# A change to a kernel

A Trainium2 kernel in raw Bass. Each change is traced through the code before it is run; then its result is given, and at the end why.

## The inputs

From the reference program:

~~~python
kernel_name = 'mk_sandwich_d1_jaxref_r8_dd99a0'
~~~

The reference program's inputs, by name, type and shape:

~~~text
L0_attn_hidden_states: float32 [16, 512, 128]
L0_attn_Wq: float32 [128, 1024]
L0_attn_Wk: float32 [128, 256]
L0_attn_Wv: float32 [128, 256]
L0_attn_Wo: float32 [1024, 128]
L0_attn_Wg1: float32 [128, 16]
L0_attn_Wg2: float32 [16, 256]
L0_attn_bg2: float32 [256]
L0_attn_g_norm_weight: float32 [64]
L0_ffn_router_w: float32 [8, 128]
L0_ffn_router_b: float32 [8]
L0_ffn_gate_w: float32 [8, 512, 128]
L0_ffn_up_w: float32 [8, 512, 128]
L0_ffn_down_w: float32 [8, 128, 512]
~~~

## The kernel

This version passes the check below. Parts that the changes do not touch are left out, as marked.

~~~python
from contextlib import ExitStack
import numpy as np
import concourse.bass as bass
from concourse import mybir
P = 128
F32 = mybir.dt.float32
U32 = mybir.dt.uint32
I32 = mybir.dt.int32
BF16 = mybir.dt.bfloat16
ALU = mybir.AluOpType
ACT = mybir.ActivationFunctionType
LOG_EXP = "natural_log_exp_and_others"
SILU = "silu_and_others"
AX = mybir.AxisListType.X
D = 64
C = 64
HID = 128
LOW = 16
PAIRS = 2
R = 4
E = 8
FF = 512
FB = FF // P
ROWS = 256
XW = HID + 2
NORM_EPS = 1e-6
LN_EPS = 1e-5
GATE_NORMALIZER = 16.0
C_IDENT, C_MASK, C_TRI, C_IOTA, C_SCAN = 0, 128, 192, 320, 328
C_EPS_HEAD, C_EPS_LN = C_SCAN + 1024, C_SCAN + 1025
C_BASE = C_SCAN + 1026
C_ONES = C_BASE + 8
C_GOAL = C_ONES + 8
C_PAD = C_GOAL + 8
PAD_ROWS = 6
TJ = 8
C_END = C_PAD + PAD_ROWS
def build(nc, x, wq, wk, wv, wo, wg1, wg2, bg2, gnorm, rw, rb, wgate, wup, wdown, consts, out):
    S, L, _ = x.shape
    NC = L // C
    NT = L // P
    T = S * L
    CAP = T + ROWS
    TILES = 2 * T // ROWS + E
    TC = T // P // TJ
    ctx = ExitStack()
    with ctx:
        def sb(name, shape, dt=F32):
            return ctx.enter_context(nc.sbuf_tensor(name, shape, dt))
        def ps(name, shape):
            return ctx.enter_context(nc.psum_tensor(name, shape, F32))
        def sem(name):
            return ctx.enter_context(nc.semaphore(name))
        xs_dram = nc.dram_tensor("expert_rows", (E * CAP + ROWS, XW), F32).ap()
        ys_dram = nc.dram_tensor("expert_out", (2 * T + ROWS, HID), F32).ap()
        x1_dram = nc.dram_tensor("after_attention", (T, HID), F32).ap()
# ... lines 57 to 72 left out
        ident = cst[:, C_IDENT:C_IDENT + P]
# ... lines 74 to 84 left out
        arena = sb("arena", [P, TC, TJ, HID])
        flat = arena[:].rearrange("p n j h -> p (n j h)")
        def gate_view(n):
            return flat[:, n * PAIRS * L:(n + 1) * PAIRS * L].rearrange("p (a l) -> p a l", a=PAIRS)
# ... lines 89 to 110 left out
        x1n = sb("x1n", [P, 2, NT, XW])
# ... lines 112 to 115 left out
        top_f = sb("top_f", [P, NT, 8])
        pick = sb("pick", [P, 2, NT, E])
        both = sb("both", [P, NT, E], BF16)
# ... lines 119 to 122 left out
        rowi = sb("rowi", [P, 2, NT], U32)
        diff = sb("diff", [P, NT])
        ediff = sb("ediff", [P, NT])
        den = sb("den", [P, NT])
        gts = sb("gts", [P, 2, NT])
        goal = sb("goal", [P, 2, NT])
        cnt = sb("cnt", [P, E])
        cnt_i = sb("cnt_i", [P, E], I32)
        til_i = sb("til_i", [P, E], I32)
        til = sb("til", [P, E])
        cum = sb("cum", [P, E])
        cum_i = sb("cum_i", [P, E], U32)
        end_i = sb("end_i", [P, E], U32)
        xt = sb("xt", [P, 2, XW])
        tail_next = sb("tail_next", [P, 2, 2])
        tail = sb("tail", [P, 2, 2])
        xtT = sb("xtT", [P, ROWS])
        y = sb("y", [P, 2, HID])
        sil = kJ[:].rearrange("p n a j -> p (n a j)")[:, 0:FB * ROWS].rearrange("p (f n) -> p f n", f=FB)
        hT = vJ[:].rearrange("p n a j -> p (n a j)")[:, 0:FB * ROWS].rearrange("p (f n) -> p f n", f=FB)
        tst = sb("tst", [P, TJ, 6])
        tmv = sb("tmv", [P, 2, TJ, 2])
        tln = sb("tln", [P, 2, TJ])
        trs = sb("trs", [P, 2, TJ])
        toff = sb("toff", [P, 2, TJ])
        W = TJ * HID
        def pieces(*homes):
            return [home[:, k * W:(k + 1) * W] for home in homes for k in range(home.shape[1] // W)]
        ya = pieces(qT[:].rearrange("p a n r c -> p (a n r c)"), kT[:].rearrange("p a n j -> p (a n j)"),
                    S_mid[:].rearrange("p n a j -> p (n a j)"))
        yb = pieces(wgate_sb[:].rearrange("p e f -> p (e f)"), wup_sb[:].rearrange("p e f -> p (e f)"))
        pA = [ps(f"pA{n}", [P, PAIRS, R * C]) for n in range(2)]
        pO = [ps(f"pO{n}", [P, 4, P]) for n in range(2)]
        pJ = [ps(f"pJ{n}", [P, 512]) for n in range(2)]
        pT = ps("pT", [P, 512])
        pW = ps("pW", [P, 512])
        four = [pA[0][:].rearrange("p a c -> p (a c)"), pA[1][:].rearrange("p a c -> p (a c)"), pJ[0][:], pJ[1][:]]
        key_bank = [pO[0][:].rearrange("p k v -> p (k v)"), pO[1][:].rearrange("p k v -> p (k v)"), pT[:]]
        key_bank.append(key_bank[0])
        def query_turn(n):
            b = n if n < 2 else 1 + n // 2 if n % 2 else None
            return b if b is not None and b < PAIRS * R else None
        def state_turn(n):
            c = n // 2 - 1 if n % 2 == 0 and n >= 2 else None
            return c
        block = ctx.enter_context(nc.Block())
        tail_ready = sem("tail_ready")
        goal_ready = sem("goal_ready")
        copied = sem("copied")
        tail_next_ready = sem("tail_next_ready")
        tail_kept = sem("tail_kept")
        y_free = sem("y_free")
        c_in = [sem(f"c_in{n}") for n in range(TC)]
        x1_back = sem("x1_back")
        c_off = sem("c_off")
        settled = sem("settled")
        rows_free = sem("rows_free")
        vJ_zero = sem("vJ_zero")
        weights_in = sem("weights_in")
# ... lines 182 to 265 left out
        xt_ready = sem("xt_ready")
# ... lines 267 to 271 left out
        y_out = sem("y_out")
        c_sum = sem("c_sum")
        c_stat = sem("c_stat")
        c_lnv = sem("c_lnv")
        c_rstd = sem("c_rstd")
        c_norm = sem("c_norm")
        c_res = sem("c_res")
        c_out = sem("c_out")
        FIRST = 1
        def at_start(j):
            return isinstance(j, int) and j == 0
        def settle(eng):
            eng.sem_inc(settled, 1)
        xv = x.rearrange("s (t p) h -> s p t h", p=P)
        x1v = x1_dram.rearrange("(s t p) h -> s p t h", p=P, t=NT)
        def seq(v, i):
            return v[bass.ds(i, 1)].rearrange("a p t h -> p (a t) h")
        def wide(ap, *shape):
            return ap.to_broadcast(list(shape))
        WEIGHTS = [(wq_sb, wq), (wk_sb, wk), (wv_sb, wv), (wo_sb, wo), (wg1_sb, wg1), (wg2_sb, wg2),
                   (bg2_sb, bg2), (gn_sb, gnorm), (rw_sb, rw), (rb_sb, rb.to_broadcast([P, E])), (cst, consts)]
        BIG = [(wgate_sb, wgate), (wup_sb, wup), (wdown_sb, wdown)]
        @block.sync
        def _(sp):
# ... lines 296 to 329 left out
            def load_rows(first):
                sp.dma_start(xt[:], xs_dram[bass.ds(first, ROWS)].rearrange("(t p) h -> p t h", p=P))\
                  .then_inc(xt_in, 16)
            def load_tile(e, t):
                sp.wait_ge(xt_psum, FIRST + t)
                settle(sp)
                sp.wait_ge(tail_next_ready, FIRST + t)
                settle(sp)
                if e == 0:
                    load_rows(t * ROWS)
                else:
                    load_rows(nc.s_assert_within(
                        (t - ends[e - 1]) * ROWS + e * CAP, min_val=e * CAP, max_val=(e + 1) * CAP - ROWS,
                        skip_runtime_bounds_check_because="tile t of expert e lies in its own rows"))
# ... lines 344 to 348 left out
            settle(sp)
            sp.wait_ge(tail_next_ready, FIRST + total)
            settle(sp)
            load_rows(E * CAP)
            sp.wait_ge(xt_in, total * 16 + 16)
            settle(sp)
            sp.wait_ge(y_out, total * 32)
            settle(sp)
            ysum = ys_dram[0:2 * T].rearrange("(k p n m) h -> k n p (m h)", k=2, p=P, m=TJ)
            ob = out.rearrange("s l h -> (s l) h").rearrange("(p n m) h -> n p (m h)", p=P, m=TJ)
            for n in range(TC):
                sp.dma_start(ya[n], ysum[0, n]).then_inc(c_in[n], 16)
                sp.dma_start(yb[n], ysum[1, n]).then_inc(c_in[n], 16)
            for n in range(TC):
                sp.wait_ge(c_res, n + 1)
                sp.dma_start(ob[n], ya[n]).then_inc(c_out, 16)
            sp.wait_ge(c_out, TC * 16)
        @block.tensor
        def _(pe):
            mm, tr = nc.tensor.matmul, nc.tensor.transpose
            def norm_transposes(j):
                pe.wait_ge(xn_ready, j * NT + NT)
                if not at_start(j):
                    pe.wait_ge(x1nT_ready, FIRST + j - 1)
                for t in range(NT):
                    last = tr(pW[:, t * P:(t + 1) * P], xn[:, t, :], ident)
                last.then_inc(xnT_psum, 1)
            def gate_weights():
                mm(pT[:, 0:PAIRS * P], wg1_sb[:], wg2_sb[:].rearrange("k p j -> k (p j)"), start=True, stop=True)\
                    .then_inc(w12_psum, 1)
            def gate_logits(j, p, routed=False):
                if p == 0:
                    pe.wait_ge(xnT_ready, j + 1)
                elif routed:
                    pe.wait_ge(base_ready, FIRST + j - 1)
                mm(pJ[p][:], w12_sb[:, p, :], xnT[:], start=True, stop=True).then_inc(z_psum, 1)
            def project_keys(j):
                pe.wait_ge(relz_ready, j * 2 + 2)
                for p in range(PAIRS):
                    mm(pJ[p][:], wk_sb[:, p, :], xnT[:], start=True, stop=True).then_inc(k_psum, 1)
            def project_values(j):
                if not at_start(j):
                    pe.wait_ge(a_ready, j * NC)
                for g in range(NT // 2):
                    for t in range(2):
                        last = mm(pA[g][:, t, :], xnT[:, (2 * g + t) * P:(2 * g + t + 1) * P], wv_sb[:],
                                  start=True, stop=True)
                    last.then_inc(v_psum, 1)
# ... lines 397 to 428 left out
            def scores(i, c):
                pe.wait_ge(q_ready, i * 8 + 8)
                if c >= 2:
                    pe.wait_ge(a_ready, i * NC + c - 1)
                for p in range(PAIRS):
                    last = mm(pA[c % 2][:, p, :], kT[:, p, c, :],
                              qT[:, p, c, :, :].rearrange("p r c -> p (r c)"), start=True, stop=True)
                last.then_inc(a_psum, 1)
# ... lines 437 to 452 left out
            def out_transposes(i, c):
                pe.wait_ge(on_ready, i * NC + c + 1)
                if c > 0:
                    pe.wait_ge(ot_ready, i * NC + c)
                for k in range(4):
                    last = tr(pT[:, k * P:(k + 1) * P], on[:, c % 2, k, :], ident)
                last.then_inc(ot_psum, 1)
# ... lines 460 to 493 left out
            def router_transposes(i):
                pe.wait_ge(x1n_ready, FIRST + i * NT + NT)
                for t in range(NT):
                    last = tr(pW[:, t * P:(t + 1) * P], x1n[:, 0, t, 0:HID], ident)
                last.then_inc(x1nT_psum, 1)
            def logits(i):
                pe.wait_ge(x1nT_ready, FIRST + i + 1)
                for t in range(NT):
                    last = mm(pJ[1][:, t * E:(t + 1) * E], x1nT[:, t, :], rw_sb[:], start=True, stop=True)
                last.then_inc(logit_psum, 1)
            def ranks(i):
                pe.wait_ge(both_ready, i + 1)
                for t in range(NT + 1):
                    o = pJ[1][:, t * E:(t + 1) * E]
                    for u in range(min(t, NT)):
                        last = mm(o, ones[:], both[:, u, :], start=(u == 0), stop=(t == NT and u == NT - 1))
                    if t < NT:
                        last = mm(o, tri[:], both[:, t, :], start=(t == 0), stop=True)
                last.then_inc(rank_psum, 1)
# ... lines 513 to 523 left out
            def turn(i, routed):
                chunks(i, True, routed)
                project_keys(i + 1)
                out_transposes(i, NC - 1)
                project_values(i + 1)
                key_transposes(i + 1)
                merge_heads(i, NT - 1, True)
                project_queries_and_states(i + 1)
# ... lines 532 to 541 left out
            def rows_transposed(t):
                pe.wait_ge(xt_in, t * 16 + 16)
                for k in range(2):
                    last = tr(pT[:, k * P:(k + 1) * P], xt[:, k, 0:HID], ident)
                last.then_inc(xt_psum, 1)
            pe.wait_ge(tail_in, 16 * len(BIG))
            pe.wait_ge(counts_ready, 1)
# ... lines 549 to 553 left out
            for e in range(E):
                with pe.Fori(0 if e == 0 else ends[e - 1], ends[e]) as t:
                    pe.wait_ge(xt_ready, t + 1)
                    for f in range(FB):
                        pe.wait_ge(h_ready, FIRST + t * FB)
                        mm(bank[f][:, 0:ROWS], wgate_sb[:, e, f * P:(f + 1) * P], xtT[:], start=True, stop=True)
                        mm(bank[f][:, ROWS:2 * ROWS], wup_sb[:, e, f * P:(f + 1) * P], xtT[:],
                           start=True, stop=True).then_inc(up_psum, 1)
                    rows_transposed(t + 1)
                    pe.wait_ge(y_ready, FIRST + t * 2)
                    for f in range(FB):
                        pe.wait_ge(h_ready, FIRST + t * FB + f + 1)
                        for k in range(2):
                            last = mm(ybank[k], hT[:, f, k * P:(k + 1) * P], wdown_sb[:, e, f, :],
                                      start=(f == 0), stop=(f == FB - 1))
                    last.then_inc(y_psum, 1)
            for n in range(TC):
                pe.wait_ge(c_in[n], 32)
                if n == 0:
                    pe.wait_ge(h_ready, FIRST + ends[E - 1] * FB)
                    pe.wait_ge(y_ready, FIRST + ends[E - 1] * 2)
                elif n >= 2:
                    pe.wait_ge(c_norm, (n - 1) * TJ)
                for half in range(2):
                    cols = slice(half * W // 2, half * W // 2 + W // 2)
                    mm(bank[n % 2 * 2 + half], ident, ya[n][:, cols], start=True, stop=False)
                    last = mm(bank[n % 2 * 2 + half], ident, yb[n][:, cols], start=False, stop=True)
                last.then_inc(c_sum, 1)
        @block.scalar
        def _(act):
            a = nc.scalar.activation
            def eps(col):
                return cst[:, col:col + 1]
            def norm_rstd(j):
                act.wait_ge(xn_stat, j * 2 * NT + 2 * NT)
                a(lnv[:, 0, :], mv[:, 0, :, 1], ACT.Ln, bias=eps(C_EPS_LN)).then_inc(xn_lnv, 1)
                act.wait_ge(xn_lnv, j + 1)
                a(rstd[:, 0, :], lnv[:, 0, :], ACT.Exp, scale=-0.5).then_inc(xn_rstd, 1)
            def norm_T(j):
                act.wait_ge(xnT_psum, j + 1)
                a(xnT[:], pW[:], ACT.Copy).then_inc(xnT_ready, 1)
            def gates(j, p):
                if not at_start(j):
                    act.wait_ge(run_ready, j * 2 - 1 + p)
                act.wait_ge(z_psum, j * 2 + p + 1)
                a(absz[:, p, :], pJ[p][:], ACT.Abs, bias=bg2_sb[:, p:p + 1]).then_inc(absz_ready, 1)
                a(relz[:, p, :], pJ[p][:], ACT.Relu, scale=-1.0, bias=nbg2_sb[:, p:p + 1])\
                    .then_inc(relz_ready, 1)
            def gate_logs(j, p):
                act.wait_ge(absz_ready, j * 2 + p + 1)
                a(absz[:, p, :], absz[:, p, :], ACT.Exp, scale=-1.0).then_inc(ez_ready, 1)
                act.wait_ge(ez_ready, j * 2 + p + 1)
                a(absz[:, p, :], absz[:, p, :], ACT.Ln, bias=1.0).then_inc(lz_ready, 1)
            def decays(j, p):
                act.wait_ge(rel_ready, j * 2 + p + 1)
                a(shrink[:, p, :], rel[:, p, :], ACT.Exp, scale=1.0 / GATE_NORMALIZER).then_inc(decay_ready, 1)
                a(grow[:, p, :], rel[:, p, :], ACT.Exp, scale=-1.0 / GATE_NORMALIZER).then_inc(decay_ready, 1)
            def steps_of(j):
                act.wait_ge(steplog_ready, j + 1)
                a(step[:, :, 0:NC - 1], step_log[:, :, 0:NC - 1], ACT.Exp,
                  scale=-1.0 / GATE_NORMALIZER).then_inc(step_ready, 1)
            def values(j):
                for g in range(NT // 2):
                    act.wait_ge(v_psum, j * 2 + g + 1)
                    tiles = vJ[:, 4 * g:4 * g + 4, :, :].rearrange("p (t o) q d -> p t o q d", o=2)
                    for odd in range(2):
                        came = slice(odd * C, odd * C + C)
                        for half in range(2):
                            goes = slice(half * D, half * D + D)
                            a(tiles[goes, :, odd, :, half * D:half * D + D],
                              pA[g][came, :, :].rearrange("p t (q h d) -> p t q h d", h=2, d=D)[:, :, :, half, :],
                              ACT.Copy).then_inc(v_ready, 1)
            def keys(j):
                for g in range(NC // 2):
                    act.wait_ge(kJ_psum, j * 4 + g + 1)
                    n = min(2, NC - 1 - 2 * g)
                    a(kJ[:, 2 * g:2 * g + n, :, :].rearrange("p c q j -> p (c q j)"), key_bank[g][:, 0:n * 2 * P],
                      ACT.Copy).then_inc(kJ_ready, 1)
            def head_norm(i, c):
                act.wait_ge(o_psum, i * NC + c + 1)
                a(sq[:, c % 2, :], pO[c % 2][:].rearrange("p k v -> p (k v)"), ACT.Square)\
                    .then_inc(sq_ready, 1)
                if c > 0:
                    out_T(i, c - 1)
                act.wait_ge(ss_ready, i * NC + c + 1)
                a(lnss[:, c % 2, :], ss[:, c % 2, :], ACT.Ln, scale=1.0 / D, bias=eps(C_EPS_HEAD))\
                    .then_inc(lnss_ready, 1)
                act.wait_ge(lnss_ready, i * NC + c + 1)
                a(rs[:, c % 2, :], lnss[:, c % 2, :], ACT.Exp, scale=-0.5).then_inc(rs_ready, 1)
            def out_T(i, c):
                act.wait_ge(ot_psum, i * NC + c + 1)
                a(oT[:, (c // 2) % 2, :, c % 2, :], pT[:].rearrange("p (b c) -> p b c", c=C), ACT.Copy,
                  scale=gn_sb[:, 0:1]).then_inc(ot_ready, 1)
            def merged_rstd(i, t):
                act.wait_ge(w_stat, (i * NT + t) * 2 + 2)
                a(lnv[:, 1, t:t + 1], mv[:, 1, t, 1:2], ACT.Ln, bias=eps(C_EPS_LN)).then_inc(w_lnv, 1)
                act.wait_ge(w_lnv, i * NT + t + 1)
                a(rstd[:, 1, t:t + 1], lnv[:, 1, t:t + 1], ACT.Exp, scale=-0.5).then_inc(w_rstd, 1)
# ... lines 652 to 675 left out
            def router_rstd(i):
                act.wait_ge(r_aggr, i * NT + NT)
                a(lnv[:, 2, :], mv[:, 2, :, 1], ACT.Ln, bias=eps(C_EPS_LN)).then_inc(r_lnv, 1)
                act.wait_ge(r_lnv, i + 1)
                a(rstd[:, 2, :], lnv[:, 2, :], ACT.Exp, scale=-0.5).then_inc(r_rstd, 1)
            def router_T(i):
                act.wait_ge(x1nT_psum, i + 1)
                a(x1nT[:].rearrange("p t j -> p (t j)"), pW[:], ACT.Copy).then_inc(x1nT_ready, 1)
# ... lines 684 to 697 left out
            def turn(i, routed):
                chunks(i, True, routed)
                out_T(i, NC - 1)
                values(i + 1)
                keys(i + 1)
                merged_rstd(i, NT - 1)
# ... lines 704 to 720 left out
            act.wait_ge(xt_psum, FIRST + 1)
            a(xtT[:], pT[:, 0:ROWS], ACT.Copy).then_inc(xt_ready, 1)
            def tile(t):
                for f in range(FB):
                    act.wait_ge(up_psum, t * FB + f + 1)
                    act.wait_ge(h_ready, FIRST + t * FB)
                    a(sil[:, f, :], bank[f][:, 0:ROWS], ACT.Silu).then_inc(silu_ready, 1)
                act.wait_ge(xt_psum, FIRST + t + 2)
                a(xtT[:], pT[:, 0:ROWS], ACT.Copy).then_inc(xt_ready, 1)
                act.wait_ge(y_psum, FIRST + t + 1)
                act.wait_ge(y_free, FIRST + t)
                act.wait_ge(tail_kept, FIRST + t + 1)
                for k in range(2):
                    a(y[:, k, :], pO[k][:, 0, :], ACT.Copy, scale=tail[:, k, 0:1]).then_inc(y_ready, 1)
            x1b = x1_dram.rearrange("(p n j) h -> n p j h", p=P, j=TJ)
            act.wait_ge(x1_out, FIRST + 16 * S)
            for n in range(TC):
                tile(n)
                act.dma_start(arena[:, n, :, :], x1b[n]).then_inc(x1_back, 16)
            with act.Fori(TC, total) as t:
                tile(t)
            act.preload_act_table_set(LOG_EXP)
            for n in range(TC):
                act.wait_ge(c_stat, (n + 1) * 2 * TJ)
                a(tln[:, n % 2, :], tmv[:, n % 2, :, 1], ACT.Ln, bias=eps(C_EPS_LN)).then_inc(c_lnv, 1)
                act.wait_ge(c_lnv, n + 1)
                a(trs[:, n % 2, :], tln[:, n % 2, :], ACT.Exp, scale=-0.5).then_inc(c_rstd, 1)
                act.wait_ge(c_off, n + 1)
                for j in range(TJ):
                    a(ya[n][:, j * HID:(j + 1) * HID], bank[n % 2 * 2 + j // NT][:, j % NT * HID:(j % NT + 1) * HID],
                      ACT.Identity, scale=trs[:, n % 2, j:j + 1], bias=toff[:, n % 2, j:j + 1]).then_inc(c_norm, 1)
        @block.vector
        def _(dve):
            v = nc.vector
            def norm_stats(j):
                dve.wait_ge(xa_in, j * 16 + 16)
                for t in range(NT):
                    v.bn_stats(st[:, 0, t, :], xa[:, t, :]).then_inc(xn_stat, 1)
                dve.wait_ge(xn_stat, j * 2 * NT + NT)
                settle(dve)
                for t in range(NT):
                    v.bn_aggr(mv[:, 0, t, :], st[:, 0, t, :]).then_inc(xn_stat, 1)
            def norm_apply(j):
                dve.wait_ge(xn_rstd, j + 1)
                for t in range(NT):
                    v.tensor_scalar(xn[:, t, :], xa[:, t, :], mv[:, 0, t, 0:1], rstd[:, 0, t:t + 1],
                                    ALU.subtract, ALU.mult).then_inc(xn_ready, 1)
            def gate_sums(j, p):
                dve.wait_ge(lz_ready, j * 2 + p + 1)
                dve.wait_ge(relz_ready, j * 2 + p + 1)
                v.tensor_tensor(relz[:, p, :], relz[:, p, :], absz[:, p, :], ALU.add).then_inc(gate_ready, 1)
                dve.wait_ge(gate_ready, j * 2 + p + 1)
                v.tensor_tensor_scan(run[:, p, :], in_chunk[:, 0:L], relz[:, p, :], 0.0, ALU.mult, ALU.add)\
                    .then_inc(run_ready, 1)
            def gate_relative(j, p):
                dve.wait_ge(run_ready, j * 2 + p + 1)
                mid = C // 2 - 1
                r3 = run[:, p, :].rearrange("p (n c) -> p n c", c=C)
                v.tensor_tensor(rel[:, p, :].rearrange("p (n c) -> p n c", c=C), r3,
                                wide(r3[:, :, mid:mid + 1], P, NC, C), ALU.subtract).then_inc(rel_ready, 1)
            def gate_steps(j):
                dve.wait_ge(rel_ready, j * 2 + 2)
                mid = C // 2 - 1
                rn = run[:].rearrange("p a (n c) -> p a n c", c=C)
                ln = rel[:].rearrange("p a (n c) -> p a n c", c=C)
                v.tensor_tensor(step_log[:, :, 0:NC - 1], ln[:, :, 0:NC - 1, C - 1], rn[:, :, 1:NC, mid], ALU.add)\
                    .then_inc(steplog_ready, 1)
            def keys(j):
                for p in range(PAIRS):
                    dve.wait_ge(decay_ready, j * 4 + 2 * p + 1)
                    dve.wait_ge(k_psum, j * 2 + p + 1)
                    for half in range(2):
                        rows = slice(half * D, half * D + D)
                        v.scalar_tensor_tensor(
                            out=kT[rows, p, :, half * C:half * C + C],
                            in0=pJ[p][rows, :].rearrange("p (n c) -> p n c", c=C), scalar=0.0,
                            in1=shrink[rows, p, :].rearrange("p (n c) -> p n c", c=C),
                            op0=ALU.max, op1=ALU.mult).then_inc(k_ready, 1)
            def query(j, b):
                dve.wait_ge(decay_ready, j * 4 + 4)
                dve.wait_ge(q_psum, j * 8 + b + 1)
                v.scalar_tensor_tensor(
                    out=qT[:, b // R, :, b % R, :], in0=four[b % 4].rearrange("p (n c) -> p n c", c=C),
                    scalar=0.0, in1=grow[:, b // R, :].rearrange("p (n c) -> p n c", c=C),
                    op0=ALU.max, op1=ALU.mult).then_inc(q_ready, 1)
# ... lines 806 to 819 left out
            def queries_and_states(j, merging):
                for n in range(2 * PAIRS * R):
                    if query_turn(n) is not None:
                        query(j, query_turn(n))
                    if state_turn(n) is not None:
                        state(j, state_turn(n))
                    if n == 1 and merging is not None:
                        merged(merging, NT - 1)
            def mask(i, c):
                dve.wait_ge(a_psum, i * NC + c + 1)
                v.tensor_tensor(
                    aT[:, c % 2, :, :].rearrange("p a (r c) -> p (a r) c", c=C),
                    pA[c % 2][:].rearrange("p a (r c) -> p (a r) c", c=C),
                    wide(causal.unsqueeze(1), P, PAIRS * R, C), ALU.mult).then_inc(a_ready, 1)
            def head_norm(i, c):
                if c + 1 < NC:
                    mask(i, c + 1)
                dve.wait_ge(sq_ready, i * NC + c + 1)
                v.tensor_reduce(ss[:, c % 2, :], sq[:, c % 2, :].rearrange("p (n d) -> p n d", d=D), AX, ALU.add)\
                    .then_inc(ss_ready, 1)
                dve.wait_ge(rs_ready, i * NC + c + 1)
                v.tensor_tensor(
                    on[:, c % 2, :, :].rearrange("p k (h d) -> p (k h) d", d=D),
                    pO[c % 2][:].rearrange("p k (h d) -> p (k h) d", d=D),
                    wide(rs[:, c % 2, :].unsqueeze(2), P, 8, D), ALU.mult).then_inc(on_ready, 1)
            def merged(i, t):
                n = i * NT + t
                dve.wait_ge(w_psum, n + 1)
                v.bn_stats(st[:, 1, t, :], pW[:, 0:HID]).then_inc(w_stat, 1)
                dve.wait_ge(w_stat, n * 2 + 1)
                settle(dve)
                v.bn_aggr(mv[:, 1, t, :], st[:, 1, t, :]).then_inc(w_stat, 1)
                dve.wait_ge(w_rstd, n + 1)
                dve.wait_ge(x1_ready, FIRST + i * NT)
                v.tensor_scalar(an[:, t, :], pW[:, 0:HID], mv[:, 1, t, 0:1], rstd[:, 1, t:t + 1],
                                ALU.subtract, ALU.mult).then_inc(an_ready, 1)
# ... lines 856 to 885 left out
            def router_stats(i):
                dve.wait_ge(x1_ready, FIRST + i * NT + NT)
                for t in range(NT):
                    v.bn_stats(st[:, 2, t, :], x1[:, t, :]).then_inc(r_stat, 1)
                dve.wait_ge(r_stat, i * NT + NT)
                settle(dve)
                for t in range(NT):
                    v.bn_aggr(mv[:, 2, t, :], st[:, 2, t, :]).then_inc(r_aggr, 1)
            def router_norm(i):
                dve.wait_ge(r_rstd, i + 1)
                dve.wait_ge(rows_free, FIRST + i)
                for t in range(NT):
                    v.tensor_scalar(x1n[:, 0, t, 0:HID], x1[:, t, :], mv[:, 2, t, 0:1], rstd[:, 2, t:t + 1],
                                    ALU.subtract, ALU.mult).then_inc(x1n_ready, 1)
            def choose(i):
                dve.wait_ge(logit_psum, i + 1)
                v.tensor_tensor(logit[:], pJ[1][:, 0:NT * E].rearrange("p (t e) -> p t e", e=E),
                                wide(rb_sb[:].unsqueeze(1), P, NT, E), ALU.add).then_inc(logit_ready, 1)
                dve.wait_ge(logit_ready, i + 1)
                settle(dve)
# ... lines 906 to 909 left out
                for t in range(NT):
                    v.max_index(top_i[:, t, :], top[:, t, :], logit[:, t, :]).then_inc(topi_ready, 1)
                v.tensor_tensor(diff[:], top[:, :, 1], top[:, :, 0], ALU.subtract).then_inc(diff_ready, 1)
                dve.wait_ge(topi_ready, i * NT + NT)
                v.tensor_copy(top_f[:], top_i[:]).then_inc(topf_ready, 1)
                dve.wait_ge(topf_ready, i + 1)
                for k in range(2):
                    v.tensor_tensor(pick[:, k, :, :], wide(iota8.unsqueeze(1), P, NT, E),
                                    wide(top_f[:, :, k:k + 1], P, NT, E), ALU.is_equal).then_inc(pick_ready, 1)
                dve.wait_ge(pick_ready, i * 2 + 2)
                v.tensor_tensor(both[:], pick[:, 0, :, :], pick[:, 1, :, :], ALU.add).then_inc(both_ready, 1)
            def weigh(i):
                dve.wait_ge(ediff_ready, i + 1)
                v.tensor_scalar(den[:], ediff[:], 1.0, None, ALU.add).then_inc(den_ready, 1)
                dve.wait_ge(den_ready, i + 1)
                v.reciprocal(gts[:, 0, :], den[:]).then_inc(g1_ready, 1)
                dve.wait_ge(g1_ready, i + 1)
                v.tensor_tensor(gts[:, 1, :], gts[:, 0, :], ediff[:], ALU.mult).then_inc(g2_ready, 1)
                dve.wait_ge(g2_ready, i + 1)
                v.tensor_copy(x1n[:, :, :, HID], gts[:]).then_inc(tail_ready, 1)
                v.tensor_copy(x1n[:].bitcast(U32)[:, :, :, HID + 1], goal[:]).then_inc(tail_ready, 1)
                dve.wait_ge(tail_ready, i * 2 + 2)
                v.tensor_scalar(goal[:], goal[:], float(L), None, ALU.add).then_inc(goal_ready, 1)
            def places(i):
                dve.wait_ge(rank_psum, i + 1)
                dve.wait_ge(base_ready, FIRST + i)
                v.tensor_tensor(place[:], pJ[1][:, 0:NT * E].rearrange("p (t e) -> p t e", e=E),
                                wide(base[:].unsqueeze(1), P, NT, E), ALU.add).then_inc(place_ready, 1)
                dve.wait_ge(place_ready, i + 1)
                v.tensor_tensor(base[:], base[:], pJ[1][:, NT * E:(NT + 1) * E], ALU.add).then_inc(base_ready, 1)
                v.tensor_tensor(placed[:], pick[:], wide(place[:].unsqueeze(1), P, 2, NT, E), ALU.mult)\
                    .then_inc(placed_ready, 1)
                dve.wait_ge(placed_ready, i + 1)
                v.tensor_reduce(rowf[:], placed[:], AX, ALU.add).then_inc(rowf_ready, 1)
                dve.wait_ge(rowf_ready, i + 1)
                v.tensor_copy(rowi[:], rowf[:]).then_inc(rowi_ready, 1)
# ... lines 946 to 948 left out
            v.tensor_copy(base[:], cst[:, C_BASE:C_BASE + E]).then_inc(const_made, 1)
            v.tensor_copy(goal[:].rearrange("p k t -> p (k t)"), cst[:, C_GOAL:C_GOAL + 8]).then_inc(const_made, 1)
            v.memset(zeros[:], 0.0).then_inc(const_made, 1)
            v.memset(kT[:], 0.0).then_inc(const_made, 1)
            v.tensor_scalar(nbg2_sb[:], bg2_sb[:], -1.0, None, ALU.mult).then_inc(const_made, 1)
            dve.wait_ge(const_made, 7)
            v.tensor_copy(zeros[:].bitcast(U32)[:, :, HID + 1], cst[:, C_PAD:C_PAD + PAD_ROWS]).then_inc(const_made, 1)
# ... lines 956 to 966 left out
            def turn(i, routed):
                chunks(i, True, routed)
                keys(i + 1)
                queries_and_states(i + 1, i)
# ... lines 971 to 981 left out
            def link(ins):
                steps[0] += 1
                ins.then_inc(dve_step, 1)
                dve.wait_ge(dve_step, steps[0])
# ... lines 986 to 995 left out
            dve.wait_ge(xt_in, 16)
            v.tensor_copy(tail_next[:].bitcast(U32), xt[:, :, HID:XW].bitcast(U32)).then_inc(tail_next_ready, 1)
            total = dve.value_load(cum_i[0:1, E - 1:E], min_val=E, max_val=TILES)
            bank = [pA[0][:].rearrange("p a c -> p (a c)"), pA[1][:].rearrange("p a c -> p (a c)"),
                    pJ[0][:], pJ[1][:]]
            with dve.Fori(0, total) as t:
# ... lines 1002 to 1008 left out
                dve.wait_ge(tail_next_ready, FIRST + t + 1)
                v.tensor_copy(tail[:].bitcast(U32), tail_next[:].bitcast(U32)).then_inc(tail_kept, 1)
                dve.wait_ge(tail_kept, FIRST + t + 1)
                dve.wait_ge(xt_in, t * 16 + 32)
                v.tensor_copy(tail_next[:].bitcast(U32), xt[:, :, HID:XW].bitcast(U32)).then_inc(tail_next_ready, 1)
            def row_stats(n):
                dve.wait_ge(c_sum, n + 1)
                for j in range(TJ):
                    v.bn_stats(tst[:, j, :], bank[n % 2 * 2 + j // NT][:, j % NT * HID:(j % NT + 1) * HID])\
                        .then_inc(c_stat, 1)
                dve.wait_ge(c_stat, n * 2 * TJ + TJ)
                for j in range(TJ):
                    v.bn_aggr(tmv[:, n % 2, j, :], tst[:, j, :]).then_inc(c_stat, 1)
            def residuals(n):
                dve.wait_ge(c_norm, (n + 1) * TJ)
                v.tensor_tensor(ya[n], ya[n], arena[:, n, :, :].rearrange("p j h -> p (j h)"), ALU.add)\
                    .then_inc(c_res, 1)
            row_stats(0)
            for n in range(TC):
                dve.wait_ge(c_rstd, n + 1)
                v.scalar_tensor_tensor(out=toff[:, n % 2, :], in0=tmv[:, n % 2, :, 0], scalar=-1.0,
                                       in1=trs[:, n % 2, :], op0=ALU.mult, op1=ALU.mult).then_inc(c_off, 1)
                if n + 1 < TC:
                    row_stats(n + 1)
                if n == 0:
                    dve.wait_ge(x1_back, 16 * TC)
                else:
                    residuals(n - 1)
            residuals(TC - 1)
        @block.gpsimd
        def _(pool):
            g = nc.gpsimd
            def mids(j, merging=None):
                pool.wait_ge(step_ready, j + 1)
                settle(pool)
                for c in range(NC - 1):
                    pool.wait_ge(raw_ready, j * (NC - 1) + c + 1)
                    settle(pool)
                    g.tensor_tensor(S_mid[:, c + 1, :, :], S_raw[:, c % 2, :, :],
                                    wide(step[:, :, c:c + 1], P, PAIRS, P), ALU.mult).then_inc(mid_ready, 1)
                    if c == 1 and merging is not None:
                        residual(merging, NT - 1)
            def residual(i, t):
# ... lines 1052 to 1055 left out
                if t == 0:
# ... lines 1057 to 1059 left out
                    settle(pool)
                g.tensor_tensor(x1[:, t, :], an[:, t, :], xr[:, t, :], ALU.add).then_inc(x1_ready, 1)
            def copy_rows(i):
                pool.wait_ge(x1n_ready, FIRST + i * NT + NT)
                settle(pool)
                g.tensor_copy(x1n[:, 1, :, 0:HID], x1n[:, 0, :, 0:HID]).then_inc(copied, 1)
                pool.wait_ge(copied, i + 1)
                settle(pool)
            def scatter(i):
                pool.wait_ge(tail_ready, i * 2 + 2)
                settle(pool)
                pool.wait_ge(rowi_ready, i + 1)
                settle(pool)
                for t in range(NT):
                    for k in range(2):
                        g.indirect_dma_start(out=xs_dram, in_=x1n[:, k, t, :], in_offset=None,
                                             out_offset=bass.IndirectOffsetOnAxis(ap=rowi[:, k, t:t + 1], axis=0))\
                            .then_inc(scattered, 16)
            def scattered_all(i):
                pool.wait_ge(scattered, (i + 1) * (16 * 2 * NT))
                pool.sem_inc(rows_free, 1)
            g.memset(vJ[:], 0.0).then_inc(vJ_zero, 1)
            mids(0)
            def turn(i, routed):
                if routed:
                    copy_rows(i - 1)
                residual(i, 0)
                if routed:
                    scatter(i - 1)
                for t in range(1, NT - 1):
                    residual(i, t)
                if routed:
                    scattered_all(i - 1)
# ... lines 1093 to 1104 left out
            with pool.Fori(0, total) as t:
                pool.wait_ge(y_ready, FIRST + t * 2 + 2)
                settle(pool)
                for k in range(2):
                    g.indirect_dma_start(
                        out=ys_dram, in_=y[:, k, :], in_offset=None,
                        out_offset=bass.IndirectOffsetOnAxis(ap=tail[:, k, 1:2].bitcast(U32), axis=0))\
                        .then_inc(y_out, 16)
                pool.wait_ge(y_out, t * 32 + 32)
                pool.sem_inc(y_free, 1)
def kernel(**inputs):
    import concourse.bacc as _bacc
    from concourse.bass_utils import run_bass_kernel_spmd as _run
    g = {n.removeprefix("L0_"): np.asarray(a) for n, a in inputs.items()}
    x = np.ascontiguousarray(g["attn_hidden_states"])
    cap = x.shape[0] * x.shape[1] + ROWS
    c = np.zeros((P, C_END), np.float32)
    c[:, C_IDENT:C_IDENT + P] = np.eye(P)
    c[:, C_MASK:C_MASK + C] = np.tile(np.triu(np.ones((C, C))), (2, 1))
    c[:, C_TRI:C_TRI + P] = np.triu(np.ones((P, P)), 1)
    c[:, C_IOTA:C_IOTA + E] = np.arange(E)
    c[:, C_SCAN:C_SCAN + 1024] = np.arange(1024) % C != 0
    c[:, C_EPS_HEAD] = D * NORM_EPS
    c[:, C_EPS_LN] = LN_EPS
    c[:, C_BASE:C_BASE + E] = np.arange(E) * cap
    c[:, C_ONES:C_ONES + E] = 1
    tokens = x.shape[0] * x.shape[1]
    c[:, C_GOAL:C_GOAL + 8] = np.arange(P)[:, None] + (np.arange(2)[:, None] * tokens + np.arange(4) * P).reshape(8)
    c[:, C_PAD:C_PAD + PAD_ROWS] = 2 * tokens + np.arange(P * PAD_ROWS).reshape(P, PAD_ROWS) % ROWS
    arrays = {
        "x": x,
        "wq": g["attn_Wq"].reshape(HID, PAIRS, 2, R, D).transpose(0, 1, 3, 2, 4).reshape(HID, PAIRS, R, P),
        "wk": g["attn_Wk"].reshape(HID, PAIRS, P),
        "wv": g["attn_Wv"],
        "wo": g["attn_Wo"].reshape(PAIRS, 2, R, D, HID).transpose(1, 3, 0, 2, 4).reshape(P, PAIRS * R, HID),
        "wg1": g["attn_Wg1"].T,
        "wg2": g["attn_Wg2"].reshape(LOW, PAIRS, P),
        "bg2": g["attn_bg2"].reshape(PAIRS, P).T,
        "gnorm": np.concatenate([g["attn_g_norm_weight"]] * 2).reshape(P, 1),
        "rw": g["ffn_router_w"].T,
        "rb": g["ffn_router_b"].reshape(1, E),
        "wgate": g["ffn_gate_w"].transpose(2, 0, 1),
        "wup": g["ffn_up_w"].transpose(2, 0, 1),
        "wdown": g["ffn_down_w"].reshape(E, HID, FB, P).transpose(3, 0, 2, 1),
        "consts": c,
    }
    arrays = {n: np.ascontiguousarray(a) for n, a in arrays.items()}
    nc = _bacc.Bacc("TRN2", target_bir_lowering=False, num_devices=1)
    args = [nc.dram_tensor(n, a.shape, F32, kind="ExternalInput").ap() for n, a in arrays.items()]
    out = nc.dram_tensor("out", x.shape, F32, kind="ExternalOutput").ap()
    build(nc, *args, out)
    r = _run(nc, [arrays], core_ids=[0])
    return r.results[0]["out"]
~~~

## The check

Each version is built for the chip and then run in the instruction-level simulator with its race detector on. The run must end, and the outputs must be finite and agree with the reference within bounds. A version can fail by a data race, a semaphore race, a deadlock, NaN or inf, wrong values, a read of memory that it has not written, or a refusal by the build. The simulator fills memory that was never written with NaN and refuses most reads of bytes that still belong to an earlier tile.

## Change 1, to the kernel above

~~~diff
--- before.py
+++ after.py
@@ -34,6 +34,8 @@
 C_PAD = C_GOAL + 8
 PAD_ROWS = 6
 TJ = 8
+DEEP = 4
+ACT_TILES = 6
 C_END = C_PAD + PAD_ROWS
 def build(nc, x, wq, wk, wv, wo, wg1, wg2, bg2, gnorm, rw, rb, wgate, wup, wdown, consts, out):
     S, L, _ = x.shape
@@ -126,6 +128,7 @@
         den = sb("den", [P, NT])
         gts = sb("gts", [P, 2, NT])
         goal = sb("goal", [P, 2, NT])
+        later = sb("later", [P, 2, NT])
         cnt = sb("cnt", [P, E])
         cnt_i = sb("cnt_i", [P, E], I32)
         til_i = sb("til_i", [P, E], I32)
@@ -140,11 +143,12 @@
         y = sb("y", [P, 2, HID])
         sil = kJ[:].rearrange("p n a j -> p (n a j)")[:, 0:FB * ROWS].rearrange("p (f n) -> p f n", f=FB)
         hT = vJ[:].rearrange("p n a j -> p (n a j)")[:, 0:FB * ROWS].rearrange("p (f n) -> p f n", f=FB)
-        tst = sb("tst", [P, TJ, 6])
-        tmv = sb("tmv", [P, 2, TJ, 2])
+        tst = sb("tst", [P, 2, TJ, 6])
+        tmv = sb("tmv", [P, DEEP, TJ, 2])
         tln = sb("tln", [P, 2, TJ])
-        trs = sb("trs", [P, 2, TJ])
-        toff = sb("toff", [P, 2, TJ])
+        trs = sb("trs", [P, DEEP, TJ])
+        tmr = sb("tmr", [P, 2, TJ])
+        toff = sb("toff", [P, DEEP, TJ])
         W = TJ * HID
         def pieces(*homes):
             return [home[:, k * W:(k + 1) * W] for home in homes for k in range(home.shape[1] // W)]
@@ -156,6 +160,10 @@
         pJ = [ps(f"pJ{n}", [P, 512]) for n in range(2)]
         pT = ps("pT", [P, 512])
         pW = ps("pW", [P, 512])
+        eight = [pA[0][:].rearrange("p a c -> p (a c)"), pA[1][:].rearrange("p a c -> p (a c)"), pJ[0][:], pJ[1][:],
+                 pW[:], pT[:], pO[0][:].rearrange("p k v -> p (k v)"), pO[1][:].rearrange("p k v -> p (k v)")]
+        def sum_of(n, j):
+            return eight[n % DEEP * 2 + j // NT][:, j % NT * HID:(j % NT + 1) * HID]
         four = [pA[0][:].rearrange("p a c -> p (a c)"), pA[1][:].rearrange("p a c -> p (a c)"), pJ[0][:], pJ[1][:]]
         key_bank = [pO[0][:].rearrange("p k v -> p (k v)"), pO[1][:].rearrange("p k v -> p (k v)"), pT[:]]
         key_bank.append(key_bank[0])
@@ -172,7 +180,12 @@
         tail_next_ready = sem("tail_next_ready")
         tail_kept = sem("tail_kept")
         y_free = sem("y_free")
-        c_in = [sem(f"c_in{n}") for n in range(TC)]
+        a_in = [sem(f"a_in{n}") for n in range(TC)]
+        b_in = [sem(f"b_in{n}") for n in range(TC)]
+        later_ready = sem("later_ready")
+        c_mr = sem("c_mr")
+        c_last = sem("c_last")
+        c_norm_v = sem("c_norm_v")
         x1_back = sem("x1_back")
         c_off = sem("c_off")
         settled = sem("settled")
@@ -352,15 +365,21 @@
             load_rows(E * CAP)
             sp.wait_ge(xt_in, total * 16 + 16)
             settle(sp)
+            ysum = ys_dram[0:2 * T].rearrange("(k p n m) h -> k n p (m h)", k=2, p=P, m=TJ)
+            ob = out.rearrange("s l h -> (s l) h").rearrange("(p n m) h -> n p (m h)", p=P, m=TJ)
+            sp.wait_ge(y_out, ends[E - 2] * 32)
+            settle(sp)
+            for n in range(TC):
+                sp.dma_start(ya[n], ysum[0, n]).then_inc(a_in[n], 16)
             sp.wait_ge(y_out, total * 32)
             settle(sp)
-            ysum = ys_dram[0:2 * T].rearrange("(k p n m) h -> k n p (m h)", k=2, p=P, m=TJ)
-            ob = out.rearrange("s l h -> (s l) h").rearrange("(p n m) h -> n p (m h)", p=P, m=TJ)
             for n in range(TC):
-                sp.dma_start(ya[n], ysum[0, n]).then_inc(c_in[n], 16)
-                sp.dma_start(yb[n], ysum[1, n]).then_inc(c_in[n], 16)
+                sp.dma_start(yb[n], ysum[1, n]).then_inc(b_in[n], 16)
             for n in range(TC):
-                sp.wait_ge(c_res, n + 1)
+                if n < TC - 1:
+                    sp.wait_ge(c_res, 2 * n + 2)
+                else:
+                    sp.wait_ge(c_last, 2)
                 sp.dma_start(ob[n], ya[n]).then_inc(c_out, 16)
             sp.wait_ge(c_out, TC * 16)
         @block.tensor
@@ -567,18 +586,32 @@
                             last = mm(ybank[k], hT[:, f, k * P:(k + 1) * P], wdown_sb[:, e, f, :],
                                       start=(f == 0), stop=(f == FB - 1))
                     last.then_inc(y_psum, 1)
-            for n in range(TC):
-                pe.wait_ge(c_in[n], 32)
+            halves = [slice(0, W // 2), slice(W // 2, W)]
+            def lower_experts(n):
+                pe.wait_ge(a_in[n], 16)
                 if n == 0:
                     pe.wait_ge(h_ready, FIRST + ends[E - 1] * FB)
+                elif n == 2:
+                    pe.wait_ge(xt_ready, ends[E - 1] + 1)
+                elif n == 3:
                     pe.wait_ge(y_ready, FIRST + ends[E - 1] * 2)
-                elif n >= 2:
-                    pe.wait_ge(c_norm, (n - 1) * TJ)
+                elif n >= DEEP:
+                    pe.wait_ge(c_norm, (n - DEEP + 1) * ACT_TILES)
+                    pe.wait_ge(c_norm_v, (n - DEEP + 1) * (TJ - ACT_TILES))
                 for half in range(2):
-                    cols = slice(half * W // 2, half * W // 2 + W // 2)
-                    mm(bank[n % 2 * 2 + half], ident, ya[n][:, cols], start=True, stop=False)
-                    last = mm(bank[n % 2 * 2 + half], ident, yb[n][:, cols], start=False, stop=True)
-                last.then_inc(c_sum, 1)
+                    mm(eight[n % DEEP * 2 + half], ident, ya[n][:, halves[half]], start=True, stop=False)
+            def upper_experts(n):
+                pe.wait_ge(b_in[n], 16)
+                for half in range(2):
+                    mm(eight[n % DEEP * 2 + half], ident, yb[n][:, halves[half]], start=False, stop=True)\
+                        .then_inc(c_sum, 1)
+            for n in range(DEEP):
+                lower_experts(n)
+            for n in range(DEEP):
+                upper_experts(n)
+            for n in range(DEEP, TC):
+                lower_experts(n)
+                upper_experts(n)
         @block.scalar
         def _(act):
             a = nc.scalar.activation
@@ -740,15 +773,22 @@
             with act.Fori(TC, total) as t:
                 tile(t)
             act.preload_act_table_set(LOG_EXP)
+            def row_rstd(n):
+                act.wait_ge(c_stat, (n + 1) * 2 * TJ)
+                a(tln[:, n % 2, :], tmv[:, n % DEEP, :, 1], ACT.Ln, bias=eps(C_EPS_LN)).then_inc(c_lnv, 1)
+                act.wait_ge(c_lnv, n + 1)
+                if n >= DEEP:
+                    act.wait_ge(c_norm_v, (n - DEEP + 1) * (TJ - ACT_TILES))
+                a(trs[:, n % DEEP, :], tln[:, n % 2, :], ACT.Exp, scale=-0.5).then_inc(c_rstd, 1)
+            row_rstd(0)
             for n in range(TC):
-                act.wait_ge(c_stat, (n + 1) * 2 * TJ)
-                a(tln[:, n % 2, :], tmv[:, n % 2, :, 1], ACT.Ln, bias=eps(C_EPS_LN)).then_inc(c_lnv, 1)
-                act.wait_ge(c_lnv, n + 1)
-                a(trs[:, n % 2, :], tln[:, n % 2, :], ACT.Exp, scale=-0.5).then_inc(c_rstd, 1)
+                if n + 1 < TC:
+                    row_rstd(n + 1)
                 act.wait_ge(c_off, n + 1)
-                for j in range(TJ):
-                    a(ya[n][:, j * HID:(j + 1) * HID], bank[n % 2 * 2 + j // NT][:, j % NT * HID:(j % NT + 1) * HID],
-                      ACT.Identity, scale=trs[:, n % 2, j:j + 1], bias=toff[:, n % 2, j:j + 1]).then_inc(c_norm, 1)
+                for j in (*range(NT, ACT_TILES), *range(NT)):
+                    a(ya[n][:, j * HID:(j + 1) * HID], sum_of(n, j),
+                      ACT.Identity, scale=trs[:, n % DEEP, j:j + 1], bias=toff[:, n % DEEP, j:j + 1])\
+                        .then_inc(c_norm, 1)
         @block.vector
         def _(dve):
             v = nc.vector
@@ -914,6 +954,9 @@
                 v.tensor_copy(top_f[:], top_i[:]).then_inc(topf_ready, 1)
                 dve.wait_ge(topf_ready, i + 1)
                 for k in range(2):
+                    v.tensor_tensor(later[:, k, :], top_f[:, :, k], top_f[:, :, 1 - k], ALU.is_gt)\
+                        .then_inc(later_ready, 1)
+                for k in range(2):
                     v.tensor_tensor(pick[:, k, :, :], wide(iota8.unsqueeze(1), P, NT, E),
                                     wide(top_f[:, :, k:k + 1], P, NT, E), ALU.is_equal).then_inc(pick_ready, 1)
                 dve.wait_ge(pick_ready, i * 2 + 2)
@@ -927,7 +970,9 @@
                 v.tensor_tensor(gts[:, 1, :], gts[:, 0, :], ediff[:], ALU.mult).then_inc(g2_ready, 1)
                 dve.wait_ge(g2_ready, i + 1)
                 v.tensor_copy(x1n[:, :, :, HID], gts[:]).then_inc(tail_ready, 1)
-                v.tensor_copy(x1n[:].bitcast(U32)[:, :, :, HID + 1], goal[:]).then_inc(tail_ready, 1)
+                dve.wait_ge(later_ready, i * 2 + 2)
+                v.scalar_tensor_tensor(out=x1n[:].bitcast(U32)[:, :, :, HID + 1], in0=later[:], scalar=float(T),
+                                       in1=goal[:], op0=ALU.mult, op1=ALU.add).then_inc(tail_ready, 1)
                 dve.wait_ge(tail_ready, i * 2 + 2)
                 v.tensor_scalar(goal[:], goal[:], float(L), None, ALU.add).then_inc(goal_ready, 1)
             def places(i):
@@ -1012,29 +1057,35 @@
                 dve.wait_ge(xt_in, t * 16 + 32)
                 v.tensor_copy(tail_next[:].bitcast(U32), xt[:, :, HID:XW].bitcast(U32)).then_inc(tail_next_ready, 1)
             def row_stats(n):
-                dve.wait_ge(c_sum, n + 1)
+                for half in range(2):
+                    dve.wait_ge(c_sum, 2 * n + half + 1)
+                    for j in range(half * NT, half * NT + NT):
+                        v.bn_stats(tst[:, n % 2, j, :], sum_of(n, j)).then_inc(c_stat, 1)
+                dve.wait_ge(c_stat, n * 2 * TJ + TJ)
+                if n >= DEEP:
+                    dve.wait_ge(c_off, n - DEEP + 1)
                 for j in range(TJ):
-                    v.bn_stats(tst[:, j, :], bank[n % 2 * 2 + j // NT][:, j % NT * HID:(j % NT + 1) * HID])\
-                        .then_inc(c_stat, 1)
-                dve.wait_ge(c_stat, n * 2 * TJ + TJ)
-                for j in range(TJ):
-                    v.bn_aggr(tmv[:, n % 2, j, :], tst[:, j, :]).then_inc(c_stat, 1)
-            def residuals(n):
-                dve.wait_ge(c_norm, (n + 1) * TJ)
-                v.tensor_tensor(ya[n], ya[n], arena[:, n, :, :].rearrange("p j h -> p (j h)"), ALU.add)\
-                    .then_inc(c_res, 1)
+                    v.bn_aggr(tmv[:, n % DEEP, j, :], tst[:, n % 2, j, :]).then_inc(c_stat, 1)
+            def normalise(n):
+                dve.wait_ge(c_rstd, n + 1)
+                dve.wait_ge(c_norm, n * ACT_TILES + ACT_TILES - NT)
+                for j in range(ACT_TILES, TJ):
+                    v.tensor_scalar(ya[n][:, j * HID:(j + 1) * HID], sum_of(n, j), tmv[:, n % DEEP, j, 0:1],
+                                    trs[:, n % DEEP, j:j + 1], ALU.subtract, ALU.mult).then_inc(c_norm_v, 1)
             row_stats(0)
+            row_stats(1)
             for n in range(TC):
-                dve.wait_ge(c_rstd, n + 1)
-                v.scalar_tensor_tensor(out=toff[:, n % 2, :], in0=tmv[:, n % 2, :, 0], scalar=-1.0,
-                                       in1=trs[:, n % 2, :], op0=ALU.mult, op1=ALU.mult).then_inc(c_off, 1)
-                if n + 1 < TC:
-                    row_stats(n + 1)
-                if n == 0:
-                    dve.wait_ge(x1_back, 16 * TC)
-                else:
-                    residuals(n - 1)
-            residuals(TC - 1)
+                if n + 2 < TC:
+                    row_stats(n + 2)
+                normalise(n)
+            n = TC - 1
+            dve.wait_ge(x1_back, 16 * TC)
+            rest = arena[:, n, :, :].rearrange("p j h -> p (j h)")
+            for half in (1, 0):
+                cols = slice(half * W // 2, half * W // 2 + W // 2)
+                dve.wait_ge(c_norm, n * ACT_TILES + (ACT_TILES - NT if half else ACT_TILES))
+                dve.wait_ge(c_norm_v, (n + 1) * (TJ - ACT_TILES))
+                v.tensor_tensor(ya[n][:, cols], ya[n][:, cols], rest[:, cols], ALU.add).then_inc(c_last, 1)
         @block.gpsimd
         def _(pool):
             g = nc.gpsimd
@@ -1112,6 +1163,34 @@
                         .then_inc(y_out, 16)
                 pool.wait_ge(y_out, t * 32 + 32)
                 pool.sem_inc(y_free, 1)
+            def offsets(n):
+                pool.wait_ge(c_rstd, n + 1)
+                settle(pool)
+                if n >= DEEP:
+                    pool.wait_ge(c_norm, (n - DEEP + 1) * ACT_TILES)
+                    settle(pool)
+                g.tensor_tensor(tmr[:, n % 2, :], tmv[:, n % DEEP, :, 0], trs[:, n % DEEP, :], ALU.mult)\
+                    .then_inc(c_mr, 1)
+                pool.wait_ge(c_mr, n + 1)
+                settle(pool)
+                g.tensor_scalar(toff[:, n % DEEP, :], tmr[:, n % 2, :], -1.0, None, ALU.mult).then_inc(c_off, 1)
+            def residuals(n):
+                for half in (1, 0):
+                    cols = slice(half * W // 2, half * W // 2 + W // 2)
+                    pool.wait_ge(c_norm, n * ACT_TILES + (ACT_TILES - NT if half else ACT_TILES))
+                    settle(pool)
+                    if half == 1:
+                        pool.wait_ge(c_norm_v, (n + 1) * (TJ - ACT_TILES))
+                        settle(pool)
+                    g.tensor_tensor(ya[n][:, cols], ya[n][:, cols],
+                                    arena[:, n, :, :].rearrange("p j h -> p (j h)")[:, cols], ALU.add)\
+                        .then_inc(c_res, 1)
+            pool.wait_ge(x1_back, 16 * TC)
+            settle(pool)
+            offsets(0)
+            for n in range(TC - 1):
+                offsets(n + 1)
+                residuals(n)
 def kernel(**inputs):
     import concourse.bacc as _bacc
     from concourse.bass_utils import run_bass_kernel_spmd as _run
@@ -1129,7 +1208,7 @@
     c[:, C_BASE:C_BASE + E] = np.arange(E) * cap
     c[:, C_ONES:C_ONES + E] = 1
     tokens = x.shape[0] * x.shape[1]
-    c[:, C_GOAL:C_GOAL + 8] = np.arange(P)[:, None] + (np.arange(2)[:, None] * tokens + np.arange(4) * P).reshape(8)
+    c[:, C_GOAL:C_GOAL + 8] = np.arange(P)[:, None] + np.tile(np.arange(4) * P, 2)
     c[:, C_PAD:C_PAD + PAD_ROWS] = 2 * tokens + np.arange(P * PAD_ROWS).reshape(P, PAD_ROWS) % ROWS
     arrays = {
         "x": x,
~~~

### Trace

1. Hunks in order.
- Constants `DEEP = 4`, `ACT_TILES = 6`.
- SBUF: new `later`, `tmr`; `tst` gets 2 slots; `tmv`, `trs`, `toff` get 4.
- PSUM: `eight` names all eight banks, `sum_of(n, j)` picks a column block.
- Semaphores: `c_in` splits into `a_in`, `b_in`; new `later_ready`, `c_mr`, `c_last`, `c_norm_v`.
- SP: `ya` loads wait only on `y_out >= ends[E - 2] * 32`; output waits change.
- PE: lower and upper sums are split over four bank pairs.
- ACT: rstd one step ahead, six of eight blocks, order 4,5,0,1,2,3.
- DVE: `later`, a new goal write, `row_stats` two ahead, `normalise`, last residual.
- Pool: `offsets`, `residuals`.
- Host: `C_GOAL` loses its `tokens` term.

2. Goal numbers. The host writes `np.arange(P)[:, None] + np.tile(np.arange(4) * P, 2)`, shape (128, 8), fitting `cst[:, C_GOAL:C_GOAL + 8]`. Both k slots hold the token number, advanced by `float(L)`. `later[:, k, :]` is 1 where expert k exceeds the other choice, so exactly one slot gets `+T`. Top-two indices are distinct. Row = token for the lower expert, T + token for the upper: each of the 2T rows is written once. The final sum is symmetric in k, so values agree. All numbers are below 2^24 and exact. The output remains an fp32 to U32 conversion, as the replaced copy did; all three operands are [P, 2, NT] in SBUF.

3. Order on `later`. The write follows `dve.wait_ge(topf_ready, i + 1)`, two increments per sequence; the read follows `later_ready, i * 2 + 2`: 2 at i=0, 4 at i=1. Can sequence i+1 overwrite it under the reader? The reader increments `tail_ready`, and DVE waits for `i * 2 + 2` before advancing goal, so it has completed. Part of `choose` is left out, but the printed lines close this.

4. Early `ya` load. Does `ysum[0, n]` read rows still being written? Rows 0..T-1 are lower-expert rows, and the lower expert is at most E-2. Tiles through E-2 number `ends[E - 2]`, since PE loops `ends[e - 1]` to `ends[e]`. Pool waits `y_out, t * 32 + 32` before the next tile, so reaching `ends[E - 2] * 32` means those tiles landed and no later tile can supply that count. Expert E-1 is always the greater one, so it writes T..2T-1, while pad rows go to 2T and above. The scatter names `out=ys_dram` whole; would that count as a conflict? The passing kernel issues eight unordered scatters naming all of `xs_dram`, and two naming `ys_dram`, so whole-tensor accounting would already conflict there. The actual bytes are disjoint. A small doubt about bookkeeping remains.

5. Destination of that load. `ya` lies on `qT`, `kT`, `S_mid`. SP has passed `xt_in, total * 16 + 16`, whose load followed `xt_psum` and `tail_next_ready` at `FIRST + total`; PE and DVE have left attention. `sil` and `hT` are on `kJ` and `vJ`, not `ya`. `yb` overwrites expert weights only after `y_out, total * 32`, behind all gate and up matmuls.

6. PE bank handover. n=0 uses pA[0], pA[1] and n=1 uses pJ: both follow `h_ready, FIRST + ends[E-1]*FB`, the last gate/up consumption. n=2 uses pW and pT; pT was last read by the `xtT` copy. `xt_ready` is one initial copy plus one per tile, total+1, exactly the wait. n=3 uses pO after both `y` copies. n=4 waits `c_norm >= 6` and `c_norm_v >= 2`, all readers of sum 0; n=7 waits 24 and 8, sum 3. Four groups stay open at once, but each half owns one complete bank, so the Trainium skill's PSUM page statement that a starting matmul clears bits over its bank does not harm another group.

7. Bank collisions between ACT and DVE. For n=0 ACT does j=4,5 in bank 1, then j=0..3 in bank 0. DVE waits `c_norm >= 2` and reads j=6,7 in bank 1 after ACT has left. For n=3 it waits 20 = 18+2. Stats for half 0 wait `2n+1`, while PE writes the half-1 bank; half 1 waits `2n+2`. `row_stats(n+2)` uses another pair. ACT starts n only behind `c_off`, hence after all stats of n.

8. Slot reuse. `tmv[0]` at n=4: Pool's read is covered by `c_off >= 1`, ACT's by the rstd chain, DVE's by `c_norm_v >= 2` at PE before `c_sum`. `tst[0]` at n=2: the `c_stat >= 24` wait in `row_stats(1)` covers the 16 increments of n=0. `trs[0]` at n=4: `c_norm_v >= 2`, `c_off`, and PE's `c_norm` wait cover all readers. `toff[0]`: Pool waits `c_norm >= 6`. `tmr[0]` at n=2: `c_rstd >= 3` comes after ACT waited `c_off >= 1`. `tln[0]` at n=2 follows the same chain.

9. Cycle search. DVE runs stats 0, 1, 2, normalise 0, stats 3, normalise 1, stats 4. Stats 4 needs PE n=4, which needs ACT and DVE work on 0, already queued. ACT norm 0 needs rstd 0, rstd 1 and `offsets(0)`; none needs `normalise(0)`. Pool does `offsets(0)`, `offsets(1)`, `residuals(0)`; `offsets(1)` needs rstd 1, issued before ACT norm 0. In the middle, stats 5 on DVE needs sum 1 consumed and `offsets(1)`, both earlier. At the last trip, stats TC-1 needs normalise TC-5. No cycle appears.

10. Residuals and output. Pool half 1 waits `6n+2` and `2(n+1)`, half 0 waits `6n+6`. At n=0: 2, 2, 6. SP waits `c_res >= 2n+2`; Pool stops at n=TC-2, and DVE does TC-1 with two `c_last` increments, which SP awaits. Both adders wait `x1_back` for 16*TC, the complete count. ACT and DVE overwrite `ya[n]` only behind `c_sum`, after PE read it.

11. Operands. Pool's new operations touch SBUF only. `ya` homes reach eight pieces with NC=8, and `yb` has eight too. SBUF growth is well under 1 KiB. New semaphores add TC+4; the omitted declarations prevent a full count.

12. Weighing: the riskiest access is the `ya` load from `ys_dram` during expert E-1; it is closed by `sp.wait_ge(y_out, ends[E - 2] * 32)` with the `later` placement. Whole-tensor race accounting is the leftover risk. The forecast is a pass.

Verdict before the run: it passes the check (chance of passing: 84 in 100).

### Result

The version passed the check. It also gave the right result on a Trainium2 chip.

## Why change 1 passed

A near version failed with a data race:

~~~text
PsumBankConflict: PSUM bank conflict (core 0): Activation READ(pA1) and the earlier DVE READ(pA1) both use PSUM bank 1, partitions 0-31, and nothing orders them: the earlier instruction is DVE instruction #2365 and engine Activation is only synchronized with DVE instructions through #2363.
[cut]
~~~

From that version to this one:

~~~diff
--- before.py
+++ after.py
@@ -786,5 +786,5 @@
                     row_rstd(n + 1)
                 act.wait_ge(c_off, n + 1)
-                for j in range(ACT_TILES):
+                for j in (*range(NT, ACT_TILES), *range(NT)):
                     a(ya[n][:, j * HID:(j + 1) * HID], sum_of(n, j),
                       ACT.Identity, scale=trs[:, n % DEEP, j:j + 1], bias=toff[:, n % DEEP, j:j + 1])\
@@ -1069,18 +1069,20 @@
             def normalise(n):
                 dve.wait_ge(c_rstd, n + 1)
+                dve.wait_ge(c_norm, n * ACT_TILES + ACT_TILES - NT)
                 for j in range(ACT_TILES, TJ):
                     v.tensor_scalar(ya[n][:, j * HID:(j + 1) * HID], sum_of(n, j), tmv[:, n % DEEP, j, 0:1],
                                     trs[:, n % DEEP, j:j + 1], ALU.subtract, ALU.mult).then_inc(c_norm_v, 1)
             row_stats(0)
+            row_stats(1)
             for n in range(TC):
-                if n + 1 < TC:
-                    row_stats(n + 1)
+                if n + 2 < TC:
+                    row_stats(n + 2)
                 normalise(n)
             n = TC - 1
             dve.wait_ge(x1_back, 16 * TC)
             rest = arena[:, n, :, :].rearrange("p j h -> p (j h)")
-            for half in range(2):
+            for half in (1, 0):
                 cols = slice(half * W // 2, half * W // 2 + W // 2)
-                dve.wait_ge(c_norm, n * ACT_TILES + (NT if half == 0 else ACT_TILES))
+                dve.wait_ge(c_norm, n * ACT_TILES + (ACT_TILES - NT if half else ACT_TILES))
                 dve.wait_ge(c_norm_v, (n + 1) * (TJ - ACT_TILES))
                 v.tensor_tensor(ya[n][:, cols], ya[n][:, cols], rest[:, cols], ALU.add).then_inc(c_last, 1)
@@ -1174,7 +1176,7 @@
                 g.tensor_scalar(toff[:, n % DEEP, :], tmr[:, n % 2, :], -1.0, None, ALU.mult).then_inc(c_off, 1)
             def residuals(n):
-                for half in range(2):
+                for half in (1, 0):
                     cols = slice(half * W // 2, half * W // 2 + W // 2)
-                    pool.wait_ge(c_norm, n * ACT_TILES + (NT if half == 0 else ACT_TILES))
+                    pool.wait_ge(c_norm, n * ACT_TILES + (ACT_TILES - NT if half else ACT_TILES))
                     settle(pool)
                     if half == 1:
~~~

The easiest break is two engines reading one PSUM bank. The change splits a sum: ACT takes blocks 0 to 5, DVE takes 6 and 7. Blocks 4 to 7 share a bank, `pA[1]` when n % DEEP is 0. Before the change ACT normalised all eight blocks, so DVE had no such read.

Two lines keep the engines apart. ACT runs `for j in (*range(NT, ACT_TILES), *range(NT))`, so 4 and 5 come first. DVE waits `dve.wait_ge(c_norm, n * ACT_TILES + ACT_TILES - NT)`: 2 at n=0, 8 at n=1. Meeting it means ACT has left the upper bank; its remaining reads, 0 to 3, use the other bank. Earlier DVE statistics are ordered before ACT through `c_stat`, `c_rstd` and `c_off`.

The near version ran `range(ACT_TILES)` on ACT, and its `normalise` waited only for `c_rstd`. Its message names an Activation read and a DVE read of `pA1`, bank 1, with ACT synchronised only through DVE #2363 and not #2365. The message gives no block or n, but by the printed waits it is block 4 or 5 against a `normalise` read, since the statistics reads are ordered through `c_stat`.

The rule comes from the message, and the PSUM skill page agrees: ScalarE and VectorE reads at once on one bank and quadrant raise `PSUM_COLLISION`. The near version on a chip: not run.

The trace in hindsight. Step 7 decided it: it puts blocks 4 to 7 in one bank and closes the clash with the wait for 2, or 20 at n=3. Step 6 is false in "Four groups stay open at once": each `lower_experts` starts two, and `for n in range(DEEP)` runs it four times before any `upper_experts`, so eight are open, one per bank. The conclusion stands.

The pass settles step 4's doubt for the checker: the early `ya` load raised no race report. It also settles step 11's open semaphore count, since the build succeeded. Step 3 met the partly omitted `choose` but rested on printed lines.

To carry over. When a change splits work on one PSUM bank between ScalarE and VectorE, check that even reads of different columns are ordered, and that the awaited count, given the other engine's loop order, means that engine has left the bank.
